# A change to a kernel

A Trainium2 kernel in raw Bass for eight cores. Each change is traced through the code before it is run; then its result is given, and at the end why.

## The reference

~~~python
import numpy as np
import jax
import jax.numpy as jnp
def _softmax(x, axis=-1):
    return jax.nn.softmax(x, axis=axis)
def _gelu(x):
    return jax.nn.gelu(x, approximate=True)
def _silu(x):
    return jax.nn.silu(x)
def _sigmoid(x):
    return jax.nn.sigmoid(x)
def _layernorm(x, axis=-1, eps=1e-5):
    m = jnp.mean(x, axis=axis, keepdims=True)
    v = jnp.var(x, axis=axis, keepdims=True)
    return (x - m) / jnp.sqrt(v + eps)
def _scatter_add(tgt, idx, src, axis=0):
    return tgt.at[idx].add(src)
def _segment_sum(src, seg, n):
    return jax.ops.segment_sum(src, seg, n)
kernel_name = 'mk_prb_d1_jaxref_1024_9348d3'
def setup_inputs(seed: int = 0):
    np.random.seed(seed)
    _w = jnp.asarray
    def _L0_attn_setup():
        import jax, jax.numpy as jnp
        import numpy as np
        import math
        D_MODEL, N_HEADS, D_K, D_C, D_HR = (1024, 8, 128, 32, 32)
        B, S = (4, 2048)
        key = jax.random.key(seed)
        ks = jax.random.split(key, 17)
        def lin(k, fan_in, fan_out):
            lim = 1.0 / math.sqrt(fan_in)
            kw, kb = jax.random.split(k)
            W = jax.random.uniform(kw, (fan_in, fan_out), jnp.float32, -lim, lim)
            b = jax.random.uniform(kb, (fan_out,), jnp.float32, -lim, lim)
            return (W, b)
        W_DQ, b_DQ = lin(ks[0], D_MODEL, D_C)
        W_UQ, b_UQ = lin(ks[1], D_C, N_HEADS * D_K)
        W_DKV, b_DKV = lin(ks[2], D_MODEL, D_C)
        W_UK, b_UK = lin(ks[3], D_C, N_HEADS * D_K)
        W_UV, b_UV = lin(ks[4], D_C, N_HEADS * D_K)
        W_QR, b_QR = lin(ks[5], D_C, N_HEADS * D_HR)
        W_KR, b_KR = lin(ks[6], D_MODEL, D_HR)
        W_O, b_O = lin(ks[7], N_HEADS * D_K, D_MODEL)
        h_t = jax.random.normal(ks[8], (B, S, D_MODEL), jnp.float32)
        return {'h_t': h_t, 'W_DQ': W_DQ, 'b_DQ': b_DQ, 'W_UQ': W_UQ, 'b_UQ': b_UQ, 'W_DKV': W_DKV, 'b_DKV': b_DKV, 'W_UK': W_UK, 'b_UK': b_UK, 'W_UV': W_UV, 'b_UV': b_UV, 'W_QR': W_QR, 'b_QR': b_QR, 'W_KR': W_KR, 'b_KR': b_KR, 'W_O': W_O, 'b_O': b_O}
    _L0_attn_in = _L0_attn_setup()
    def _L0_ffn_setup():
        import jax, jax.numpy as jnp
        import numpy as np
        B, T, D, E, FF, K = (4, 1024, 1024, 8, 2048, 2)
        SINKHORN_ITERS = 3
        def _sinkhorn(log_alpha, iters=SINKHORN_ITERS):
            for _ in range(iters):
                log_alpha = log_alpha - jax.nn.logsumexp(log_alpha, axis=-1, keepdims=True)
                log_alpha = log_alpha - jax.nn.logsumexp(log_alpha, axis=-2, keepdims=True)
            gates = jnp.exp(log_alpha)
            return gates / (jnp.sum(gates, axis=-1, keepdims=True) + 1e-08)
        key = jax.random.key(seed)
        ks = jax.random.split(key, 7)
        scale = 0.02
        return {'x': jax.random.normal(ks[0], (B, T, D), dtype=jnp.float32), 'router_w': jax.random.normal(ks[1], (E, D), dtype=jnp.float32) * scale, 'router_b': jnp.zeros((E,), dtype=jnp.float32), 'temperature': jnp.ones((1,), dtype=jnp.float32) * 0.5, 'wg': jax.random.normal(ks[2], (E, D, FF), dtype=jnp.float32) * scale, 'wp': jax.random.normal(ks[3], (E, D, FF), dtype=jnp.float32) * scale, 'wo': jax.random.normal(ks[4], (E, FF, D), dtype=jnp.float32) * scale}
    _L0_ffn_in = _L0_ffn_setup()
    _d = {
        "L0_attn_h_t": _L0_attn_in["h_t"],
        "L0_attn_W_DQ": _L0_attn_in["W_DQ"],
        "L0_attn_b_DQ": _L0_attn_in["b_DQ"],
        "L0_attn_W_UQ": _L0_attn_in["W_UQ"],
        "L0_attn_b_UQ": _L0_attn_in["b_UQ"],
        "L0_attn_W_DKV": _L0_attn_in["W_DKV"],
        "L0_attn_b_DKV": _L0_attn_in["b_DKV"],
        "L0_attn_W_UK": _L0_attn_in["W_UK"],
        "L0_attn_b_UK": _L0_attn_in["b_UK"],
        "L0_attn_W_UV": _L0_attn_in["W_UV"],
        "L0_attn_b_UV": _L0_attn_in["b_UV"],
        "L0_attn_W_QR": _L0_attn_in["W_QR"],
        "L0_attn_b_QR": _L0_attn_in["b_QR"],
        "L0_attn_W_KR": _L0_attn_in["W_KR"],
        "L0_attn_b_KR": _L0_attn_in["b_KR"],
        "L0_attn_W_O": _L0_attn_in["W_O"],
        "L0_attn_b_O": _L0_attn_in["b_O"],
        "L0_ffn_router_w": _L0_ffn_in["router_w"],
        "L0_ffn_router_b": _L0_ffn_in["router_b"],
        "L0_ffn_temperature": _L0_ffn_in["temperature"],
        "L0_ffn_wg": _L0_ffn_in["wg"],
        "L0_ffn_wp": _L0_ffn_in["wp"],
        "L0_ffn_wo": _L0_ffn_in["wo"],
    }
    _x0 = _d["L0_attn_h_t"]
    _d["L0_attn_h_t"] = jax.random.normal(jax.random.fold_in(jax.random.key(seed), 1), (8, 2048, 1024), dtype=_x0.dtype)
    del _x0
    return _d
def reference(L0_attn_h_t, L0_attn_W_DQ, L0_attn_b_DQ, L0_attn_W_UQ, L0_attn_b_UQ, L0_attn_W_DKV, L0_attn_b_DKV, L0_attn_W_UK, L0_attn_b_UK, L0_attn_W_UV, L0_attn_b_UV, L0_attn_W_QR, L0_attn_b_QR, L0_attn_W_KR, L0_attn_b_KR, L0_attn_W_O, L0_attn_b_O, L0_ffn_router_w, L0_ffn_router_b, L0_ffn_temperature, L0_ffn_wg, L0_ffn_wp, L0_ffn_wo):
    def _L0_attn_ref(h_t, W_DQ, b_DQ, W_UQ, b_UQ, W_DKV, b_DKV, W_UK, b_UK, W_UV, b_UV, W_QR, b_QR, W_KR, b_KR, W_O, b_O):
        import jax, jax.numpy as jnp
        import numpy as np
        import math
        D_MODEL, N_HEADS, D_K, D_C, D_HR = (1024, 8, 128, 32, 32)
        B, S = (4, 2048)
        b, s, _ = h_t.shape
        c_q = h_t @ W_DQ + b_DQ
        c_kv = h_t @ W_DKV + b_DKV
        q_c = (c_q @ W_UQ + b_UQ).reshape(b, s, N_HEADS, D_K).transpose(0, 2, 1, 3)
        k_c = (c_kv @ W_UK + b_UK).reshape(b, s, N_HEADS, D_K).transpose(0, 2, 1, 3)
        v_c = (c_kv @ W_UV + b_UV).reshape(b, s, N_HEADS, D_K).transpose(0, 2, 1, 3)
        q_r = (c_q @ W_QR + b_QR).reshape(b, s, N_HEADS, D_HR).transpose(0, 2, 1, 3)
        k_r = (h_t @ W_KR + b_KR)[:, None, :, :]
        k_r = jnp.broadcast_to(k_r, (b, N_HEADS, s, D_HR))
        q = jnp.concatenate([q_c, q_r], axis=-1)
        k = jnp.concatenate([k_c, k_r], axis=-1)
        scale = 1.0 / math.sqrt(D_K + D_HR)
        scores = jnp.einsum('bhsd,bhtd->bhst', q, k) * scale
        attn = jax.nn.softmax(scores, axis=-1)
        o = jnp.einsum('bhst,bhtd->bhsd', attn, v_c)
        o = o.transpose(0, 2, 1, 3).reshape(b, s, N_HEADS * D_K)
        return o @ W_O + b_O
    def _L0_ffn_ref(x, router_w, router_b, temperature, wg, wp, wo):
        import jax, jax.numpy as jnp
        import numpy as np
        B, T, D, E, FF, K = (4, 1024, 1024, 8, 2048, 2)
        SINKHORN_ITERS = 3
        def _sinkhorn(log_alpha, iters=SINKHORN_ITERS):
            for _ in range(iters):
                log_alpha = log_alpha - jax.nn.logsumexp(log_alpha, axis=-1, keepdims=True)
                log_alpha = log_alpha - jax.nn.logsumexp(log_alpha, axis=-2, keepdims=True)
            gates = jnp.exp(log_alpha)
            return gates / (jnp.sum(gates, axis=-1, keepdims=True) + 1e-08)
        temp = jnp.maximum(temperature, 0.1)
        scores = (jnp.einsum('btd,ed->bte', x, router_w) + router_b) / temp
        gates = _sinkhorn(scores)
        topk_vals, topk_idx = jax.lax.top_k(gates, K)
        topk_gates = topk_vals / (jnp.sum(topk_vals, axis=-1, keepdims=True) + 1e-08)
        g = jax.nn.relu(jnp.einsum('btd,edf->btef', x, wg))
        p = jnp.einsum('btd,edf->btef', x, wp)
        all_out = jnp.einsum('btef,efd->bted', g * p, wo)
        gathered = jnp.take_along_axis(all_out, topk_idx[..., None], axis=2)
        expert_out = jnp.sum(gathered * topk_gates[..., None], axis=2)
        return x + expert_out
    x = L0_attn_h_t
    xn = _layernorm(x, axis=-1)
    x = x + _L0_attn_ref(xn, L0_attn_W_DQ, L0_attn_b_DQ, L0_attn_W_UQ, L0_attn_b_UQ, L0_attn_W_DKV, L0_attn_b_DKV, L0_attn_W_UK, L0_attn_b_UK, L0_attn_W_UV, L0_attn_b_UV, L0_attn_W_QR, L0_attn_b_QR, L0_attn_W_KR, L0_attn_b_KR, L0_attn_W_O, L0_attn_b_O) + _L0_ffn_ref(xn, L0_ffn_router_w, L0_ffn_router_b, L0_ffn_temperature, L0_ffn_wg, L0_ffn_wp, L0_ffn_wo)
    return x
~~~

## The kernel

This version passes the check below. Parts that the changes do not touch are left out, as marked.

~~~python
import math
import contextlib
import numpy as np
import ml_dtypes
import concourse.bass as bass
import concourse.mybir as mybir
F32 = mybir.dt.float32
BF16 = mybir.dt.bfloat16
F16 = mybir.dt.float16
I32 = mybir.dt.int32
AF = mybir.ActivationFunctionType
ALU = mybir.AluOpType
AX = mybir.AxisListType
D = 1024
# ... lines 15 to 18 left out
E = 8
FF = 2048
EPS = 1e-5
SC = 1.0 / math.sqrt(DK + DHR)
CAP = 544
# ... lines 24 to 36 stand in the diff
             + ["t_pre", "t_tr", "t_pj", "t_tm", "t_q", "t_s", "t_pv", "t_uz", "t_gt", "t_wp",
# ... lines 38 to 44 stand in the diff
GPOS = {"A1": 0, "A2": 1, "P1": 2, "P2": 3, "A3": 4, "P3": 5, "A4": 6}
GLEN = 7
A5POS = 3 * GLEN
RKPOS = A5POS + 10
LSPOS = RKPOS + 6
def gate_steps(n):
    out = []
    if n < 3 * GLEN:
        for nm, o in GPOS.items():
            if n % GLEN == o:
                out.append((nm, n // GLEN))
    if n == A5POS:
        out.append(("A5", 0))
    if n == RKPOS:
        out.append(("RK", 0))
    if n == LSPOS:
        out.append(("LS", 0))
# ... lines 62 to 64 left out
    nv = len([x for x in V_TILES if x <= i])
    return nv, i + 1 - nv
UNIT_OF = {_e: _e + 1 for _e in range(7)}
# ... lines 68 to 73 stand in the diff
    if e not in UNIT_OF:
        return []
    return list(range(K1 if e == 0 else 0, 16))
def next_unit(e):
    return UNIT_OF.get(e + 1)
def projected(e, ft):
    if e % 2 == 0 or ft not in YFT:
        return []
    i = 4 * (e // 2) + 2 * YFT.index(ft)
    return [i, i + 1]
def plan():
    where, before, last, order = {}, {}, {}, [0, 1, 2, 3]
    def use(u, allowed):
        k = [x for x in order if x in allowed][0]
        order.remove(k)
        order.append(k)
# ... lines 90 to 108 left out
        for ft in range(16):
# ... lines 110 to 127 left out
def freed(use):
# ... lines 129 to 151 left out
    if k == "G":
        return "s_relu", 16 * i + use[2] + 1
    if k == "P":
        return "v_h", 16 * i + use[2] + 1
    if JORD[use[2]] == 4:
        return "v_er", 2 * i + 1
    return "v_ea", 5 * i + use[2] + 1
def build_nc(T):
    NT = T // 128
    NB = T // 512
    WHERE, BEFORE = plan()
    nc = bass.Bass("TRN2", target_bir_lowering=False)
    dx = nc.dram_tensor("x", [T, D], F32, kind="ExternalInput").ap()
    dy = nc.dram_tensor("y", [T, D], F32, kind="ExternalOutput").ap()
    dw = {}
    for nm, shp in [("wo_attn", [H * DK, D]), ("wg", [E, D, FF]), ("wp", [E, D, FF]), ("wexp", [E, FF, D]),
# ... lines 168 to 177 stand in the diff
        for nm, shp, dt in [
            ("cb", [128, 512], BF16), ("cf", [128, KW], F32), ("tok", [128, NT, 1], F32), ("io", [128, 5], F16), ("rb16", [128, 2 * NT], F16),
            ("wcat", [128, 8, 104], BF16),
            ("rbB", [128, 8], F32), ("tmpB", [128, 4], F32), ("epsc", [128, 1], F32),
            ("P96", [128, T], BF16), ("kk2", [128, T], BF16), ("ckt", [128, NT, 32], BF16),
            ("Gt", [128, 8, 64], BF16), ("gcst", [128, 8], BF16), ("wpr", [128, 2, D], BF16), ("c0", [1, D], BF16),
            ("qt", [128, 2, 2, 512], BF16), ("Eb", [128, 4, 1024], BF16),
            ("ucp", [128, 512], F32), ("zcp", [128, 512], F32), ("rz", [128, 512], F32),
# ... lines 186 to 193 stand in the diff
            ("rl", [128, 2, CAP], BF16),
        ]:
            S[nm] = en(nc.sbuf_tensor("s_" + nm, shp, dt)).ap()
        pb = en(nc.psum_tensor("psum8", [128, 4096], F32)).ap()
        pbf = pb.bitcast(BF16)
        m = {s: en(nc.semaphore("sem_" + s)) for s in SEM_NAMES}
# ... lines 200 to 202 left out
        for q, nm in enumerate(("eyeb", "onesb", "ltri")):
# ... lines 204 to 206 left out
        S["ec"] = S["cf"][:, KE:KE + 24].rearrange("p (k e) -> p k e", k=3)
        S["bcat"] = S["cf"][0:96, KB:KB + 1]
# ... lines 209 to 217 stand in the diff
        xbk = [S["xT"][:, :, 0:512], S["Eb"].rearrange("p a b -> p (a b)")[:, 0:4096].rearrange(
            "p (c t) -> p c t", c=8)]
        pre = S["yg"].rearrange("p a b -> p (a b)").bitcast(BF16)
# ... lines 221 to 224 left out
        lav = S["la"].rearrange("p (i e) -> p i e", e=8)
        gexv = S["gex"].rearrange("p (i e) -> p i e", e=8)
# ... lines 227 to 230 left out
        oh1 = S["oh"][:, 0, :].rearrange("p (i e) -> p i e", e=8)
        oh2 = S["oh"][:, 1, :].rearrange("p (i e) -> p i e", e=8)
        obh = S["yg"].rearrange("p a b -> p (a b)").bitcast(F16)[:, 0:4096].rearrange("p (b j) -> p b j", j=32)
# ... lines 234 to 238 left out
        gk = S["gk"].rearrange("p (i e) -> p i e", e=8)
# ... lines 240 to 258 left out
        def _(q):
# ... lines 260 to 263 left out
            q.dma_start(out=S["cb"], in_=dw["pb"]).then_inc(m["qc"], 16)
            q.dma_start(out=S["cf"], in_=dw["pk"][:, 0:KW]).then_inc(m["qc2"], 16)
            q.dma_start(out=wst, in_=dw["pk"][:, KW:KF].rearrange("p (k w) -> p k w", k=3)).then_inc(m["qc2"], 16)
            for i in range(2, XSLOTS):
                load_x(i)
# ... lines 269 to 280 stand in the diff
                    i = 4 * b + k
                    q.dma_start(out=yg[k], in_=dy[i * 128:(i + 1) * 128, :]).then_inc(m["al%d" % k], 16)
                for k in range(4):
                    i = 4 * b + k
                    q.wait_ge(m["v_y"], i + 1)
                    q.dma_start(out=dy[i * 128:(i + 1) * 128, :], in_=yg[k]).then_inc(m["as"], 16)
            q.wait_ge(m["yi"], 16 * NT)
            q.wait_ge(m["as"], 16 * NT)
            q.wait_ge(m["sc"], 80 * E)
            q.wait_ge(m["v_fl"], 1)
            bad = q.value_load(S["fl"][0:1, 1:2])
            with q.If(bad > 0):
                q.wait_ge(m["r_sl"], 8)
                q.dma_start(out=dxs2.rearrange("(j p) d -> p j d", p=128),
                            in_=rzr.unsqueeze(1).broadcast_to([128, E * REG // 128, D])).then_inc(m["r_z"], 16)
# ... lines 296 to 300 left out
                for b in range(E * 4):
# ... lines 302 to 305 left out
                    for j in range(4):
                        n = 4 * b + j
                        q.wait_ge(m["r_so"], n + 1)
                        q.dma_start(out=dor2[n * 128:(n + 1) * 128, :], in_=S["yg"][:, 0, :]).then_inc(m["r_st"], 16)
                for i in range(NT):
# ... lines 311 to 314 left out
                    q.dma_start(out=dy[i * 128:(i + 1) * 128, :], in_=rgx[:, 0, :]).then_inc(m["r_y"], 16)
                q.wait_ge(m["r_y"], 16 * NT)
        @block.gpsimd
        def _(g):
            g.memset(warm, 0.0).then_inc(m["p_wm"], 1)
            g.dma_start(out=pre[0:33, 0:4096], in_=dw["pw"]).then_inc(m["qk"], 16)
            g.dma_start(out=S["c0"], in_=dw["bo"].rearrange("(o d) -> o d", o=1)).then_inc(m["qk"], 16)
            g.dma_start(out=S["Gt"][64:97, :, 32:64], in_=dw["pq"].rearrange("p (h c) -> p h c", h=8)).then_inc(m["qk"], 16)
            def load_w(e, i):
                w = NW * e + i
                dst = ring[:, w % NW, :]
                if i < 8:
                    hf, gp, ch = i // 4, (i % 4) // 2, i % 2
                    if e >= 1:
                        g.wait_ge(m["t_p" if gp else "t_g"], 16 * (e - 1) + 8 * hf + 8)
                    src = dw["wp" if gp else "wg"][e, :, hf * 1024:(hf + 1) * 1024]
                    g.dma_start(out=dst.rearrange("p (c f) -> p c f", c=4),
                                in_=src.rearrange("(p c) f -> p c f", c=8)[:, 4 * ch:4 * ch + 4, :]).then_inc(m["w%d" % i], 16)
                else:
                    k = i - 8
                    if e >= 1:
                        if k < 3:
                            g.wait_ge(m["t_wf"], 3 * (e - 1) + k + 1)
                        else:
                            g.wait_ge(m["t_o"], 5 * e)
# ... lines 340 to 370 stand in the diff
                        g.wait_ge(m["yg%d" % j], 16 * (e + 1))
                g.wait_ge(m["v_ea"], 5 * e + q + 1)
                j = JORD[q]
                r = 128 if j < 4 else 32
                off = bass.IndirectOffsetOnAxis(ap=S["lsts"][0:r, 5 * e + j:5 * e + j + 1], axis=0)
                g.indirect_dma_start(out=dy, out_offset=off, in_=yg[j][0:r, :], in_offset=None,
                                     bounds_check=T - 1, oob_is_err=False).then_inc(m["sc"], 16)
            for i in range(NT):
                g.wait_ge(m["s_xn"], i + 1)
                g.tensor_scalar(xin[:, i % XSLOTS, :], xin[:, i % XSLOTS, :], S["rsd"][:, i, 1:2], S["nmr"][:, i:i + 1],
                                ALU.mult, ALU.add).then_inc(m["p_r"], 1)
                if i == 0:
                    g.wait_ge(m["qc"], 16)
                    g.tensor_copy(iobj, iob.unsqueeze(2).broadcast_to([128, 128, 32])).then_inc(m["p_mv"], 1)
                if i == 12:
                    g.wait_ge(m["x3"], 32)
                    load_w(0, 0)
                    load_w(0, 1)
            g.wait_ge(m["w0"], 16)
            load_w(0, 2)
            g.wait_ge(m["w1"], 16)
            load_w(0, 3)
            g.wait_ge(m["w2"], 16)
            g.wait_ge(m["yi"], 16 * NT)
            load_w(0, 4)
            load_w(0, 5)
            g.wait_ge(m["t_pj"], NB)
            g.wait_ge(m["v_tk"], 1)
            g.wait_ge(m["v_t"], 18)
            g.tensor_tensor(oev.rearrange("p (k i) e -> p k i e", k=2),
                            S["oh"].rearrange("p k (i e) -> p k i e", e=8),
                            S["tok"].unsqueeze(1).broadcast_to([128, 2, NT, 8]), ALU.mult).then_inc(m["p_mv"], 1)
            g.wait_ge(m["p_mv"], 2)
            g.wait_ge(m["v_g"], 40)
            g.tensor_tensor(obv[:, 0:NT, :].rearrange("p j (e a) -> p j e a", a=5),
# ... lines 406 to 431 stand in the diff
                if e + 1 < E:
                    for i in range(8, NW):
                        load_w(e + 1, i)
            g.wait_ge(m["v_fl"], 1)
            bad = g.value_load(S["fl"][0:1, 1:2])
            with g.If(bad > 0):
                g.wait_ge(m["r_z"], 16)
                for i in range(NT):
                    g.wait_ge(m["r_xn"], i + 1)
                    for k in range(2):
                        g.indirect_dma_start(out=dxs2, out_offset=bass.IndirectOffsetOnAxis(ap=rsl[:, k, i:i + 1], axis=0),
                                             in_=rxn, in_offset=None).then_inc(m["r_sc"], 16)
                for b in range(E * 4):
# ... lines 445 to 458 left out
                g.wait_ge(m["r_st"], 16 * E * 16)
                for i in range(NT):
                    if i >= 1:
                        g.wait_ge(m["r_vy"], i)
                    for k in range(2):
                        g.indirect_dma_start(out=rgg[:, k, :], out_offset=None, in_=dor2,
                                             in_offset=bass.IndirectOffsetOnAxis(ap=rsl[:, k, i:i + 1], axis=0)
                                             ).then_inc(m["r_g"], 16)
                    g.wait_ge(m["r_x"], 16 * (NT + i + 1))
                    g.tensor_scalar(rgx[:, 0, :], rgx[:, 0, :], S["rsd"][:, i, 1:2], S["nmr"][:, i:i + 1],
                                    ALU.mult, ALU.add).then_inc(m["r_pr"], 1)
        @block.tensor
        def _(t):
# ... lines 472 to 474 left out
            def prep_transposes():
                t.wait_ge(m["qk"], 3 * 16)
# ... lines 477 to 685 left out
            def up(e, ft, i, nm, sem):
                k = take((nm, e, ft))
                for c in range(8):
# ... lines 689 to 691 left out
                    wt = ring[:, wi, :].rearrange("p (c f) -> p c f", c=4)
# ... lines 693 to 696 left out
            def down(e, q):
                k = take(("O", e, q))
                j = JORD[q]
                for f in range(16):
# ... lines 701 to 704 left out
                    wt = ring[:, 8 + f // 4, :].rearrange("p (f d) -> p f d", f=4)
# ... lines 706 to 712 left out
            def down_rest(e, q):
                k = take(("O", e, q))
                for f4 in range(4):
                    wt = ring[:, 8 + f4, :].rearrange("p (f d) -> p f d", f=4)
# ... lines 717 to 761 left out
            with t.If(bad > 0):
                for b in range(E * 4):
# ... lines 764 to 771 left out
                    for ft in range(16):
# ... lines 773 to 777 left out
                        for i, sem in ((0, "r_tg"), (1, "r_tp")):
                            wt = rwc[:, i, :].rearrange("p (c f) -> p c f", c=8)
# ... lines 780 to 785 left out
                    for j in range(4):
# ... lines 787 to 789 left out
                        for f in range(16):
                            wt = rwc[:, 2 + f // 4, :].rearrange("p (f d) -> p f d", f=4)
# ... lines 792 to 834 left out
        def _(v):
# ... lines 836 to 961 left out
                done(v.tensor_tensor(S["selb"].rearrange("p (i e) -> p i e", e=8), oh1, oh2, ALU.add))
# ... lines 963 to 975 left out
            def ranks_of(k):
                o = k * 1024
                v.wait_ge(m["t_gt"], 10)
                rk = pb[:, o:o + 128].rearrange("p (i e) -> p i e", e=8)
                v.tensor_tensor(gexv, oh1, rk, ALU.mult).then_inc(m["v_g"], 1)
                v.tensor_tensor(lav, oh2, rk, ALU.mult).then_inc(m["v_g"], 1)
                v.tensor_copy(S["rk"], pb[:, o:o + 128]).then_inc(m["v_t"], 1)
                v.reduce_max(gs[0:1, 0, 7:8], pb[0:1, o + 512:o + 520], axis=AX.X).then_inc(m["v_t"], 1)
                r, a = S["rab"][:, 0], S["rab"][:, 1]
                v.wait_ge(m["v_g"], 32)
                v.reduce_sum(r[:, 0, :].unsqueeze(2), gexv, axis=AX.X).then_inc(m["v_g"], 1)
                v.reduce_sum(r[:, 1, :].unsqueeze(2), lav, axis=AX.X).then_inc(m["v_g"], 1)
                v.wait_ge(m["v_t"], 27)
                v.tensor_copy(S["fl"][0:1, 0:1], gs[0:1, 0, 7:8]).then_inc(m["v_t"], 1)
                v.wait_ge(m["v_g"], 34)
                v.tensor_scalar(a, r, 128.0, None, ALU.is_ge).then_inc(m["v_g"], 1)
                for q in range(3):
                    v.wait_ge(m["v_g"], 35 + q)
                    v.scalar_tensor_tensor(a, r, 128.0 * (q + 2), a, ALU.is_ge, ALU.add).then_inc(m["v_g"], 1)
# ... lines 995 to 1004 left out
                v.tensor_tensor(obh, iobj, rb.unsqueeze(1).broadcast_to([128, 128, 2 * NT]), ALU.is_equal
                                ).then_inc(m["v_ob"], 1)
                v.wait_ge(m["v_g"], 40)
                v.tensor_tensor(obv[:, NT:2 * NT, :].rearrange("p j (e a) -> p j e a", a=5),
                                oev[:, NT:2 * NT, :].unsqueeze(3).broadcast_to([128, NT, 8, 5]),
                                oa[:, NT:2 * NT, :].unsqueeze(2).broadcast_to([128, NT, 8, 5]), ALU.mult
                                ).then_inc(m["v_ob"], 1)
            def lists_of(k):
                o = k * 1024
                v.wait_ge(m["t_gt"], 11)
                v.tensor_scalar(S["lst"], pb[:, o:o + 40], -1.0, 0.0, ALU.add, ALU.max).then_inc(m["v_ls"], 1)
            def scatter_lists(k):
                o = k * 1024
                v.tensor_scalar(S["lz"], pb[:, o:o + 40], 0.0, float(2 * T), ALU.is_equal, ALU.mult).then_inc(m["v_ls"], 1)
# ... lines 1019 to 1029 stand in the diff
            def copy_unit(u):
                v.wait_ge(m["t_pv"], 16 * (u + 1))
                v.wait_ge(m["v_un"], u)
# ... lines 1033 to 1035 left out
            def finish_unit(u):
# ... lines 1037 to 1039 left out
                else:
                    v.wait_ge(m["s_uz"], 2)
                v.reciprocal(S["rz"], S["zcp"]).then_inc(m["v_rz"], 1)
                v.wait_ge(m["v_rz"], 2 * u + 1)
                v.tensor_tensor(S["un"][:, gg, qb * 512:(qb + 1) * 512], S["ucp"], S["rz"], ALU.mult
                                ).then_inc(m["v_un"], 1)
                v.reduce_max(S["zst"][:, u:u + 1], S["zcp"], axis=AX.X)
                v.tensor_reduce(S["zst"][:, 8 + u:9 + u], S["zcp"], axis=AX.X, op=ALU.min).then_inc(m["v_rz"], 1)
            def add_expert(e, q):
# ... lines 1049 to 1061 stand in the diff
                    v.scalar_tensor_tensor(yt, rs[0:32, :], w, yt, ALU.mult, ALU.add).then_inc(m["v_er"], 1)
                    v.wait_ge(m["v_er"], 2 * e + 2)
                    v.scalar_tensor_tensor(yt, rs[32:64, :], w, yt, ALU.mult, ALU.add).then_inc(m["v_ea"], 1)
            def add_projection(i):
                v.wait_ge(m["al%d" % (i % 4)], 16 * (i // 4 + 1))
                v.wait_ge(m["t_y"], i + 1)
                v.tensor_tensor(yg[i % 4], yg[i % 4], slot(WHERE[("Y", i)]), ALU.add).then_inc(m["v_y"], 1)
            def gating(n2):
                for nm, it in gate_steps(n2):
                    if nm == "A1":
                        v.wait_ge(m["s_g"], 4 * it + 1)
                        v.reduce_sum(gs[:, :, 1:2], gexv, axis=AX.X).then_inc(m["v_g"], 1)
                    if nm == "A2":
                        v.wait_ge(m["s_g"], 4 * it + 2)
                        v.tensor_tensor(lav, lav, gs[:, :, 2:3].broadcast_to([128, NT, 8]), ALU.subtract
                                        ).then_inc(m["v_g"], 1)
                        v.wait_ge(m["v_g"], 10 * it + 4)
                        v.reduce_max(cs[:, 0, :], laT, axis=AX.X).then_inc(m["v_g"], 1)
                    if nm == "P1":
                        o = WHERE[(nm, it)] * 1024
                        v.wait_ge(m["t_gt"], 3 * it + 1)
                        v.reduce_max(gs[0:8, 0, 3:4], pb[0:8, o:o + 128], axis=AX.X).then_inc(m["v_g"], 1)
                        v.wait_ge(m["v_g"], 10 * it + 6)
                        v.tensor_scalar(cs[0:8, 1, :], S["eyef"][0:8, 0:8], gs[0:8, 0, 3:4], None, ALU.mult
                                        ).then_inc(m["v_g"], 1)
                    if nm == "P2":
                        o = WHERE[(nm, it)] * 1024
                        v.wait_ge(m["t_gt"], 3 * it + 2)
                        v.tensor_tensor(lav, lav, pb[:, o:o + 8].unsqueeze(1).broadcast_to([128, NT, 8]),
                                        ALU.subtract).then_inc(m["v_g"], 1)
                    if nm == "A3":
                        v.wait_ge(m["s_g"], 4 * it + 3)
                        v.reduce_sum(cs[:, 2, :], gexT, axis=AX.X).then_inc(m["v_g"], 1)
                    if nm == "A4":
                        v.wait_ge(m["s_g"], 4 * it + 4)
                        v.tensor_tensor(lav, lav, cs[:, 3, :].unsqueeze(1).broadcast_to([128, NT, 8]),
                                        ALU.subtract).then_inc(m["v_g"], 1)
                        if it < 2:
# ... lines 1100 to 1105 stand in the diff
                        lists_of(WHERE[(nm, it)])
            def weights(i):
                k = WHERE[("W", i)]
                v.wait_ge(m["t_wp"], i + 1)
                if i < 2:
                    v.tensor_copy(S["wpr"][:, i, :], slot(k)).then_inc(m["v_pre"], 1)
                else:
                    v.wait_ge(m["qk"], 3 * 16)
                    for dh in range(2):
                        v.tensor_tensor(S["c0"][:, dh * 512:(dh + 1) * 512], bank(2 * k + dh)[0:1, :],
                                        S["c0"][:, dh * 512:(dh + 1) * 512], ALU.add).then_inc(m["v_pre"], 1)
# ... lines 1117 to 1132 left out
            def range_sums():
                v.reduce_max(cs[:, 0, 0:1], S["zst"][:, 0:8], axis=AX.X).then_inc(m["v_zf"], 1)
                v.tensor_reduce(cs[:, 0, 1:2], S["zst"][:, 8:16], axis=AX.X, op=ALU.min).then_inc(m["v_zf"], 1)
# ... lines 1136 to 1139 left out
                v.tensor_tensor(cs[:, 0, 3:4], cs[:, 0, 0:1], cs[:, 0, 2:3], ALU.add).then_inc(m["v_zf"], 1)
            def set_flag():
                v.tensor_scalar(gs[0:1, 0, 6:7], gs[0:1, 0, 7:8], float(CAP), None, ALU.is_gt).then_inc(m["v_fl2"], 1)
                v.wait_ge(m["t_zf"], 1)
                v.wait_ge(m["v_fl2"], 2)
# ... lines 1145 to 1153 stand in the diff
                    n = 16 * e + ft
                    v.wait_ge(m["s_relu"], n + 1)
                    v.wait_ge(m["t_p"], n + 1)
                    v.tensor_tensor(hT[:, ft, :].rearrange("p (a b) -> p a b", a=2),
                                    S["rl"][:, n % 2, :].rearrange("p (a b) -> p a b", a=2),
                                    slot(k).rearrange("p (a b) -> p a b", a=2)[:, :, 0:HC], ALU.mult
                                    ).then_inc(m["v_h"], 1)
                    if e == 0 and ft in WFT:
                        weights(WFT.index(ft))
                    for i in projected(e, ft):
                        add_projection(i)
                    if e + 1 == E and ft == 10:
                        range_sums()
                for q in range(5):
                    add_expert(e, q)
                    if q == 2 and next_unit(e) is not None:
                        evac_q(next_unit(e), WHERE[("Q", next_unit(e))])
# ... lines 1171 to 1176 stand in the diff
                        copy_unit(UNIT_OF[e])
                    if q == 2 and e in UNIT_OF:
                        finish_unit(UNIT_OF[e])
            v.wait_ge(m["v_fl"], 1)
            bad = v.value_load(S["fl"][0:1, 1:2])
            with v.If(bad > 0):
                v.wait_ge(m["sc"], 80 * E)
                v.memset(rzr, 0.0).then_inc(m["r_sl"], 1)
                v.memset(rrl, 1.0).then_inc(m["r_sl"], 1)
                v.tensor_tensor(gk, S["rk"].rearrange("p (i e) -> p i e", e=8),
                                S["ec"][:, 2:3, :].broadcast_to([128, NT, 8]), ALU.add).then_inc(m["r_sl"], 1)
                v.wait_ge(m["r_sl"], 3)
                v.tensor_tensor(gexv, oh1, gk, ALU.mult).then_inc(m["r_sl"], 1)
                v.tensor_tensor(lav, oh2, gk, ALU.mult).then_inc(m["r_sl"], 1)
                v.wait_ge(m["r_sl"], 5)
                v.reduce_sum(gs[:, :, 0:1], gexv, axis=AX.X).then_inc(m["r_sl"], 1)
                v.reduce_sum(gs[:, :, 1:2], lav, axis=AX.X).then_inc(m["r_sl"], 1)
                v.wait_ge(m["r_sl"], 7)
                v.tensor_copy(rsl.rearrange("p k i -> p i k"), gs[:, :, 0:2]).then_inc(m["r_sl"], 1)
                for b in range(E * 4):
# ... lines 1197 to 1200 left out
                    for ft in range(16):
# ... lines 1202 to 1204 left out
                        v.tensor_tensor(hT[:, ft, 0:512], S["rl"][:, 0, 0:512], bank(1), ALU.mult).then_inc(m["r_vh"], 1)
                for i in range(NT):
                    for h in range(H):
# ... lines 1208 to 1212 left out
                        v.reduce_max(rst[:, 0:1], pb[:, 0:T], axis=AX.X).then_inc(m["r_vz"], 1)
                        v.wait_ge(m["r_vz"], 2 * n + 1)
                        v.tensor_scalar(rst[:, 1:2], rst[:, 0:1], -SC, None, ALU.mult).then_inc(m["r_vm"], 1)
# ... lines 1216 to 1239 left out
        def _(s):
# ... lines 1241 to 1276 left out
            def exp(n2):
# ... lines 1278 to 1280 left out
                s.activation(out=S["Eb"][:, n2 % 4, :], in_=slot(WHERE[("S", n2)]), func=AF.Exp, scale=SC
                             ).then_inc(m["s_ex"], 1)
            def gating(n2):
                for nm, it in gate_steps(n2):
                    if nm == "A1":
                        s.wait_ge(m["v_g"], 10 * it + 2)
                        s.activation(out=S["gex"], in_=S["la"], func=AF.Exp).then_inc(m["s_g"], 1)
                    if nm == "A2":
                        s.wait_ge(m["v_g"], 10 * it + 3)
                        s.activation(out=gs[:, :, 2:3].squeeze(2), in_=gs[:, :, 1:2].squeeze(2), func=AF.Ln
                                     ).then_inc(m["s_g"], 1)
                    if nm == "A3":
                        s.wait_ge(m["v_g"], 10 * it + 8)
                        s.activation(out=S["gex"], in_=S["la"], func=AF.Exp).then_inc(m["s_g"], 1)
                    if nm == "A4":
                        o = WHERE[("P3", it)] * 1024
                        s.wait_ge(m["t_gt"], 3 * it + 3)
                        s.activation(out=cs[:, 3, :], in_=pb[:, o:o + 8], func=AF.Ln).then_inc(m["s_g"], 1)
                    if nm == "A5":
                        s.wait_ge(m["v_g"], 30)
                        s.activation(out=S["gex"], in_=S["la"], func=AF.Exp).then_inc(m["s_g"], 1)
            for n2 in range(32 + 2 * K1):
                exp(n2)
                gating(n2)
                if n2 == 33:
                    s.wait_ge(m["t_pv"], 16)
                    s.activation(out=S["ucp"], in_=bank(6), func=AF.Copy).then_inc(m["s_uz"], 1)
                    s.activation(out=S["zcp"], in_=bank(7), func=AF.Copy).then_inc(m["s_uz"], 1)
            for e in range(E):
                u = UNIT_OF.get(e)
                kts = key_tiles(e)
                for ft in range(16):
                    k = WHERE[("G", e, ft)]
                    n = 16 * e + ft
                    s.wait_ge(m["t_g"], n + 1)
                    if n >= 2:
                        s.wait_ge(m["v_h"], n - 1)
                    s.activation(out=S["rl"][:, n % 2, :].rearrange("p (a b) -> p a b", a=2),
                                 in_=slot(k).rearrange("p (a b) -> p a b", a=2)[:, :, 0:HC], func=AF.Relu
                                 ).then_inc(m["s_relu"], 1)
                    if ft < len(kts):
                        exp(32 * u + 2 * kts[ft])
                        exp(32 * u + 2 * kts[ft] + 1)
                q = JORD.index(4)
# ... lines 1325 to 1330 stand in the diff
            with s.If(bad > 0):
                s.wait_ge(m["r_sl"], 8)
# ... lines 1333 to 1338 left out
                for b in range(E * 4):
# ... lines 1340 to 1345 left out
                    for j in range(4):
# ... lines 1347 to 1350 left out
                        s.activation(out=S["yg"][:, 0, :], in_=pb[:, 2 * 512:4 * 512], func=AF.Copy).then_inc(m["r_so"], 1)
# ... lines 1352 to 1390 left out
def kernel(**inputs):
    from concourse.bass_utils import run_bass_kernel_spmd
    x = np.asarray(inputs["L0_attn_h_t"], np.float32)
    B, T, _ = x.shape
# ... lines 1395 to 1398 left out
~~~

## The check

Each version is built for the chip and then run in the instruction-level simulator with its race detector on. The run must end, and the outputs must be finite and agree with the reference within bounds. A version can fail by a data race, a semaphore race, a deadlock, NaN or inf, wrong values, a read of memory that it has not written, or a refusal by the build. The simulator fills memory that was never written with NaN and refuses most reads of bytes that still belong to an earlier tile.

## Change 1, to the kernel above

~~~diff
--- before.py
+++ after.py
@@ -24,13 +24,13 @@
 HC = CAP // 2
 REG = 2048
 ZMAX = 1e25
-ROWS = E * CAP
+RW = D + 2 * E
 NW = 12
 KB, KR, KT, KE, KV, KP, KI, KO, KW = 0, 1, 9, 10, 34, 50, 51, 179, 307
 KF = KW + 768
 BF = ml_dtypes.bfloat16
 XSLOTS = 12
-SEM_NAMES = (["qc", "qk", "qwo", "qc2", "xw", "xs", "yi", "wt", "wl", "sc", "as"]
+SEM_NAMES = (["qc", "qk", "qwo", "qc2", "xw", "xs", "yi", "wt", "sc", "as"]
              + ["x%d" % i for i in range(XSLOTS)]
              + ["al%d" % i for i in range(4)] + ["yg%d" % i for i in range(5)]
              + ["w%d" % i for i in range(NW)]
@@ -38,7 +38,7 @@
                 "t_x", "t_g", "t_p", "t_o", "t_wf", "t_y",
                 "v_pre", "v_st", "v_nm", "v_tr", "v_tm", "v_q", "v_uz", "v_rz", "v_un", "v_g", "v_t",
                 "v_h", "v_x", "v_ea", "v_y", "v_wt",  "v_zf", "v_wc", "v_rt", "v_ob", "v_ls", "p_mv", "p_wm", "v_tk", "s_tr", "v_fl", "v_fl2", "t_zf",
-                "s_sd", "s_xn", "s_pj", "s_ex", "s_g", "s_relu", "s_uz", "v_er", "s_rs", "p_r"]
+                "s_sd", "s_xn", "s_pj", "s_ex", "s_g", "s_relu", "s_uz", "v_er", "v_wl", "s_rs", "p_r"]
              + ["r_z", "r_x", "r_xn", "r_sc", "r_sl", "r_xs", "r_w", "r_wo", "r_tx", "r_vx", "r_tg", "r_tp", "r_sr", "r_vh",
                 "r_to", "r_so", "r_st", "r_tq", "r_vq", "r_ts", "r_vm", "r_se", "r_te", "r_ve", "r_tu", "r_vz",
                 "r_vu", "r_tn", "r_vn", "r_ty", "r_g", "r_pr", "r_vc", "r_vy", "r_y"])
@@ -68,6 +68,7 @@
 K1 = 8
 JORD = (0, 4, 1, 2, 3)
 XAT = ((0, 1), (), (2, 3), (4,), ())
+GFT = ((1, 2, 3, 4, 5), (10, 11, 12, 13, 14))
 WFT = (7, 8, 9)
 YFT = (5, 6)
 def key_tiles(e):
@@ -168,10 +169,9 @@
                     ("pw", [33, 4 * D]), ("pq", [33, H * DHR]), ("bo", [D]), ("pk", [128, KF])]:
         dw[nm] = nc.dram_tensor(nm, shp, F32, kind="ExternalInput").ap()
     dw["pb"] = nc.dram_tensor("pb", [128, 512], BF16, kind="ExternalInput").ap()
-    dxn = nc.dram_tensor("xn_rows", [T, D], BF16, kind="Internal").ap()
+    dxn = nc.dram_tensor("xn_rows", [T, RW], BF16, kind="Internal").ap()
     dxs2 = nc.dram_tensor("xs_all", [E * REG, D], BF16, kind="Internal").ap()
     dor2 = nc.dram_tensor("out_all", [E * REG, D], F32, kind="Internal").ap()
-    dwt = nc.dram_tensor("w_rows", [T, E], F32, kind="Internal").ap()
     with contextlib.ExitStack() as stack:
         en = stack.enter_context
         S = {}
@@ -186,8 +186,8 @@
             ("un", [128, 2, T], BF16), ("zst", [128, 16], F32),
             ("bst", [128, 4, 12], F32), ("mv", [128, NT, 2], F32), ("rsd", [128, NT, 2], F32), ("nmr", [128, NT], F32),
             ("la", [128, 128], F32), ("gex", [128, 128], F32), ("gs", [128, 16, 8], F32), ("cs", [128, 4, 8], F32),
-            ("oh", [128, 2, 128], F32), ("gk", [128, 128], F32), ("selb", [128, 128], BF16), ("rk", [128, 128], F32),
-            ("lst", [128, 40], I32), ("lsts", [128, 40], I32), ("lz", [128, 40], F32), ("wl", [128, 2, 5, E], F32),
+            ("oh", [128, 2, 128], F32), ("gk", [128, 128], F32), ("wr", [128, 128], F32), ("selb", [128, 128], BF16), ("rk", [128, 128], F32),
+            ("lst", [128, 40], I32), ("lsts", [128, 40], I32), ("lz", [128, 40], F32), ("wl", [128, 2, 5], F32),
             ("rab", [128, 2, 2, NT], F32), ("w12", [128, 2, NT], F32), ("cnt", [128, 8], BF16), ("fl", [1, 4], I32),
             ("xT", [128, 8, CAP], BF16), ("yg", [128, 4, D], F32),
             ("moe", [128, 16 * D], BF16), ("ring", [128, NW, 4096], BF16),
@@ -209,9 +209,10 @@
         wst = S["un"][:, 1, :].bitcast(F32)[:, 0:768].rearrange("p (k w) -> p k w", k=3)
         xn = S["moe"].rearrange("p (i d) -> p i d", i=NT)
         hT = S["moe"][:, 0:16 * CAP].rearrange("p (f t) -> p f t", f=16)
-        xsb = S["moe"][:, 16 * CAP:16 * CAP + 5 * D].rearrange("p (j d) -> p j d", j=5)
+        xsb = S["moe"][:, 16 * CAP:16 * CAP + 5 * RW].rearrange("p (j d) -> p j d", j=5)
+        xsw = S["moe"][:, 16 * CAP:16 * CAP + 5 * RW].bitcast(F32).rearrange("p (j d) -> p j d", j=5)[:, :, D // 2:]
         yg = [S["yg"][:, j, :] for j in range(4)]
-        yg.append(S["moe"][:, 16 * CAP + 5 * D:16 * CAP + 7 * D].bitcast(F32))
+        yg.append(S["moe"][:, 16 * CAP + 5 * RW:16 * CAP + 5 * RW + 2 * D].bitcast(F32))
         rs = S["moe"][0:64, 16 * CAP:16 * CAP + 2 * D].bitcast(F32)
         WO = ring[:, 8:10, :].rearrange("p a (c d) -> p (a c) d", d=D)
         xin = ring[:, 4:10, :].rearrange("p a b -> p (a b)").bitcast(F32).rearrange("p (s d) -> p s d", s=XSLOTS)
@@ -269,12 +270,13 @@
             for i in range(NT):
                 q.wait_ge(m["p_r"], i + 1)
                 q.dma_start(out=dy[i * 128:(i + 1) * 128, :], in_=xin[:, i % XSLOTS, :]).then_inc(m["yi"], 16)
-                q.dma_start(out=dxn[i * 128:(i + 1) * 128, :], in_=xn[:, i, :]).then_inc(m["xw"], 16)
+                q.dma_start(out=dxn[i * 128:(i + 1) * 128, 0:D], in_=xn[:, i, :]).then_inc(m["xw"], 16)
                 if i + XSLOTS < NT:
                     q.wait_ge(m["yi"], 16 * (i + 1))
                     load_x(i + XSLOTS)
             q.wait_ge(m["v_wt"], 3)
-            q.dma_start(out=dwt.rearrange("(i p) e -> p i e", p=128), in_=gexv).then_inc(m["wt"], 16)
+            q.dma_start(out=dxn.rearrange("(i p) w -> p i w", p=128)[:, :, D:RW],
+                        in_=S["wr"].bitcast(BF16).rearrange("p (i w) -> p i w", i=NT)).then_inc(m["wt"], 16)
             for b in range(NB):
                 q.wait_ge(m["sc"], 80 * (2 * b + 1))
                 for k in range(4):
@@ -340,31 +342,25 @@
                     src = dw["wexp"][e, k * 512:(k + 1) * 512, :]
                     g.dma_start(out=dst.rearrange("p (f d) -> p f d", f=4),
                                 in_=src.rearrange("(f p) d -> p f d", p=128)).then_inc(m["w%d" % i], 16)
-            def gather_x(e):
-                if e >= 1:
+            def gather_x(e, j):
+                if j == 0 and e >= 1:
                     g.wait_ge(m["t_x"], 5 * e)
-                if e >= 2:
+                if j == 0 and e >= 2:
                     g.wait_ge(m["v_ea"], 5 * (e - 2) + 2)
-                for j in range(5):
-                    r = 128 if j < 4 else 32
-                    g.indirect_dma_start(out=xsb[0:r, j, :], out_offset=None, in_=dxn,
-                                         in_offset=bass.IndirectOffsetOnAxis(ap=S["lst"][0:r, 5 * e + j:5 * e + j + 1], axis=0)
-                                         ).then_inc(m["xs"], 16)
-            def gather_y(e):
-                if e >= 1:
+                r = 128 if j < 4 else 32
+                off = bass.IndirectOffsetOnAxis(ap=S["lst"][0:r, 5 * e + j:5 * e + j + 1], axis=0)
+                g.indirect_dma_start(out=xsb[0:r, j, :], out_offset=None, in_=dxn, in_offset=off
+                                     ).then_inc(m["xs"], 16)
+            def gather_y(e, q):
+                if q == 0 and e >= 1:
                     g.wait_ge(m["sc"], 80 * e)
-                if e % 2 == 1:
+                if q == 0 and e % 2 == 1:
                     g.wait_ge(m["as"], 64 * (e // 2 + 1))
-                for j in JORD:
-                    r = 128 if j < 4 else 32
-                    off = bass.IndirectOffsetOnAxis(ap=S["lst"][0:r, 5 * e + j:5 * e + j + 1], axis=0)
-                    g.indirect_dma_start(out=S["wl"][0:r, e % 2, j, :], out_offset=None, in_=dwt, in_offset=off
-                                         ).then_inc(m["wl"], 16)
-                for j in JORD:
-                    r = 128 if j < 4 else 32
-                    off = bass.IndirectOffsetOnAxis(ap=S["lst"][0:r, 5 * e + j:5 * e + j + 1], axis=0)
-                    g.indirect_dma_start(out=yg[j][0:r, :], out_offset=None, in_=dy, in_offset=off
-                                         ).then_inc(m["yg%d" % j], 16)
+                j = JORD[q]
+                r = 128 if j < 4 else 32
+                off = bass.IndirectOffsetOnAxis(ap=S["lst"][0:r, 5 * e + j:5 * e + j + 1], axis=0)
+                g.indirect_dma_start(out=yg[j][0:r, :], out_offset=None, in_=dy, in_offset=off
+                                     ).then_inc(m["yg%d" % j], 16)
             def scatter_y(e, q):
                 if q == 0:
                     for j in range(5):
@@ -406,26 +402,34 @@
                             oev[:, 0:NT, :].unsqueeze(3).broadcast_to([128, NT, 8, 5]),
                             oa[:, 0:NT, :].unsqueeze(2).broadcast_to([128, NT, 8, 5]), ALU.mult).then_inc(m["p_mv"], 1)
             g.wait_ge(m["xw"], NT * 16)
+            g.wait_ge(m["wt"], 16)
             g.wait_ge(m["v_ls"], 1)
-            gather_x(0)
+            for j in range(5):
+                gather_x(0, j)
             g.dma_start(out=WO, in_=dw["wo_attn"].rearrange("(c p) d -> p c d", p=128)).then_inc(m["qwo"], 16)
             load_w(0, 6)
             load_w(0, 7)
             load_w(0, 10)
             load_w(0, 11)
-            g.wait_ge(m["t_wp"], 3)
-            load_w(0, 8)
-            load_w(0, 9)
-            g.wait_ge(m["wt"], 16)
-            g.wait_ge(m["v_ls"], 3)
-            gather_y(0)
             for e in range(E):
+                xft, yft = (GFT[1], GFT[0]) if e in (2, 4, 6) else GFT
+                for ft in range(16):
+                    if ft == 8 and e + 1 < E:
+                        for i in range(4):
+                            load_w(e + 1, i)
+                    if e == 0 and ft == 9:
+                        g.wait_ge(m["t_wp"], 3)
+                        load_w(0, 8)
+                        load_w(0, 9)
+                        g.wait_ge(m["v_ls"], 3)
+                    if ft in xft and e + 1 < E:
+                        g.wait_ge(m["t_g"], 16 * e + ft)
+                        gather_x(e + 1, xft.index(ft))
+                    if ft in yft:
+                        g.wait_ge(m["t_g"], 16 * e + ft)
+                        gather_y(e, yft.index(ft))
                 if e + 1 < E:
-                    gather_x(e + 1)
-                if e >= 1:
-                    gather_y(e)
-                if e + 1 < E:
-                    for i in range(8):
+                    for i in range(4, 8):
                         load_w(e + 1, i)
                 for q in range(5):
                     scatter_y(e, q)
@@ -1019,11 +1023,13 @@
                 v.wait_ge(m["v_ls"], 2)
                 v.scalar_tensor_tensor(S["lsts"], pb[:, o:o + 40], -1.0, S["lz"], ALU.add, ALU.add).then_inc(m["v_ls"], 1)
             def weight_rows():
-                for k, (oh, dst) in enumerate(((oh1, gexv), (oh2, lav))):
+                wr = S["wr"].rearrange("p (i e) -> p i e", e=8)
+                v.wait_ge(m["v_t"], 25)
+                for k, (oh, dst) in enumerate(((oh1, wr), (oh2, gk))):
                     v.tensor_tensor(dst, oh, S["w12"][:, k, :].unsqueeze(2).broadcast_to([128, NT, 8]), ALU.mult
                                     ).then_inc(m["v_wt"], 1)
                 v.wait_ge(m["v_wt"], 2)
-                v.tensor_tensor(gexv, gexv, lav, ALU.add).then_inc(m["v_wt"], 1)
+                v.tensor_tensor(wr, wr, gk, ALU.add).then_inc(m["v_wt"], 1)
             def evac_q(u, k):
                 v.wait_ge(m["t_q"], u + 1)
                 v.tensor_copy(S["qt"][:, u % 2, :, :].rearrange("p a b -> p (a b)"), slot(k)).then_inc(m["v_q"], 1)
@@ -1049,13 +1055,13 @@
                 j = JORD[q]
                 ps = slot(WHERE[("O", e, q)])
                 v.wait_ge(m["t_o"], 5 * e + q + 1)
-                v.wait_ge(m["wl"], 80 * (e + 1))
+                v.wait_ge(m["v_wl"], 2 * e + 2)
                 v.wait_ge(m["yg%d" % j], 16 * (e + 1))
                 if j < 4:
-                    v.scalar_tensor_tensor(yg[j], ps, S["wl"][:, e % 2, j, e:e + 1], yg[j], ALU.mult, ALU.add
+                    v.scalar_tensor_tensor(yg[j], ps, S["wl"][:, e % 2, j:j + 1], yg[j], ALU.mult, ALU.add
                                            ).then_inc(m["v_ea"], 1)
                 else:
-                    w, yt = S["wl"][0:32, e % 2, j, e:e + 1], yg[j][0:32, :]
+                    w, yt = S["wl"][0:32, e % 2, j:j + 1], yg[j][0:32, :]
                     v.wait_ge(m["s_rs"], e + 1)
                     v.tensor_tensor(rs, rs, ps[0:64, :], ALU.add).then_inc(m["v_er"], 1)
                     v.wait_ge(m["v_er"], 2 * e + 1)
@@ -1100,6 +1106,7 @@
                             d1(it + 1)
                     if nm == "A5":
                         top2()
+                        weight_rows()
                     if nm == "RK":
                         ranks_of(WHERE[(nm, it)])
                     if nm == "LS":
@@ -1145,9 +1152,12 @@
                 v.tensor_tensor(gs[0:1, 0, 5:6], gs[0:1, 0, 6:7], bank(6)[0:1, 0:1], ALU.add).then_inc(m["v_fl2"], 1)
                 v.wait_ge(m["v_fl2"], 3)
                 v.tensor_scalar(S["fl"][0:1, 1:2], gs[0:1, 0, 5:6], 1.0, None, ALU.min).then_inc(m["v_fl"], 1)
+            def slot_weights(e):
+                v.tensor_copy(S["wl"][:, e % 2, 0:4].unsqueeze(2), xsw[:, 0:4, e:e + 1]).then_inc(m["v_wl"], 1)
+                v.tensor_copy(S["wl"][0:32, e % 2, 4:5], xsw[0:32, 4, e:e + 1]).then_inc(m["v_wl"], 1)
             for j in range(5):
                 evac_rows(0, j)
-            weight_rows()
+            slot_weights(0)
             for e in range(E):
                 for ft in range(16):
                     k = WHERE[("P", e, ft)]
@@ -1171,6 +1181,8 @@
                     if e + 1 < E:
                         for j in XAT[q]:
                             evac_rows(e + 1, j)
+                            if j == 0:
+                                slot_weights(e + 1)
                     elif q == 0:
                         set_flag()
                     if q == 0 and e in UNIT_OF:
@@ -1325,6 +1337,7 @@
                 s.wait_ge(m["t_o"], 5 * e + q + 1)
                 if e + 1 < E:
                     s.wait_ge(m["t_x"], 5 * (e + 1) + 2)
+                    s.wait_ge(m["v_wl"], 2 * (e + 2))
                 s.activation(out=rs, in_=slot(WHERE[("O", e, q)])[64:128, :], func=AF.Copy).then_inc(m["s_rs"], 1)
             s.wait_ge(m["v_fl"], 1)
             bad = s.value_load(S["fl"][0:1, 1:2])
~~~

### Trace

1. Hunks in order.
 - Constants: `ROWS` goes; `RW = D + 2 * E` = 1040.
 - Semaphores: `wl` goes, `v_wl` comes. `GFT` is new.
 - DRAM: `dxn` is [T, 1040]; `dwt` goes.
 - SBUF: `wr` [128,128] F32 is added; `wl` shrinks to [128,2,5].
 - Views: `xsb` has pitch 1040, `xsw` is its F32 weight tail, `yg[4]` moves.
 - Sync: the row store goes to columns 0:D; the weight store goes to D:RW.
 - Pool: `gather_x(e, j)` and `gather_y(e, q)` are single gathers placed by ft and gated on `t_g`. `load_w(e+1, 0..3)` moves to ft 8, and `load_w(0, 8)`, `load_w(0, 9)` move to ft 9.
 - Vector: `weight_rows` runs at A5 with `wr` and `gk`; `slot_weights` is new; `add_expert` waits on `v_wl`.
 - Scalar: the `rs` copy also waits on `v_wl`.

2. Space. In bytes per partition:
 - `cb` to `epsc`: 1024+1228+64+10+64+1664+32+16+4 = 4106.
 - `P96`, `kk2`, `ckt`, `Gt`, `gcst`, `wpr`, `c0`: 16400, running total 20506.
 - `qt`, `Eb`, `ucp`, `zcp`, `rz`: 18432, total 38938.
 - `un`, `zst`, `bst`, `mv`, `rsd`, `nmr`: 8768, total 47706.
 - `la`, `gex`, `gs`, `cs`: 1664, total 49370.
 - `oh`, `gk`, `wr`, `selb`, `rk`: 2816, total 52186.
 - `lst`, `lsts`, `lz`, `wl`: 520. `rab`, `w12`, `cnt`, `fl`: 416. Total 53122.
 - `xT` 8704, `yg` 16384, `moe` 32768, `ring` 98304, `rl` 2176: total 211458.
 The Trainium skill's SBUF page gives about 208 KiB usable, which is about 212,800. The margin is about 1,400 bytes, more than small padding of the odd-sized tensors takes. It fits.

3. Views. `xsb` covers `moe` elements 8704 to 13904, and `yg[4]` covers 13904 to 15952 of 16384. Both start on 4 bytes. `xsw` bitcasts 5200 to 2600 F32, 520 per j, and `[D // 2:]` leaves 8. The copy shapes are [128,4,1] to [128,4,1] and [32,1] to [32,1], all SBUF F32 on VectorE, so they are legal.

4. Are the weight bytes written before they are gathered? `wr` has 16 tiles of 8 F32, or 16 bf16 units each, which matches D:RW. Sync waits `v_wt` 3, and the DMA raises `wt` to 16. Pool waits `xw` 256 and `wt` 16 before `gather_x(0, j)`. All 1040 columns of `dxn` are written by then.

5. Does that new wait close a cycle? `v_wt` reaches 3 at A5 (step 21), before `v_ls` 1 (step 37), which Pool already awaits. Sync's earlier stores need `p_r` 16, which Pool gives in its first loop. No cycle shows.

6. Does `weight_rows` at A5 see finished operands? `ranks_of` waits `v_t` 27 after two more increments of its own, so `top2` ends at 25. `wait_ge(m["v_t"], 25)` covers `oh1`, `oh2`, `w12` and any `gk` use that `done` counts. The in-place sum waits `v_wt` 2. `gexv` and `lav`, which `ranks_of` uses, are no longer written here. The body of `top2` is left out, and so are its uses of `gk`.

7. Pool order for e = 0: x gathers at ft 1 to 5, loads at ft 8 on `t_g`/`t_p` 8, `t_wp` 3 at ft 9, y gathers at ft 10 to 14. PE reaches `t_wp` 3 around ft 9 without needing anything Pool issues later. For e = 3: x at 1 to 5, while y at 10 waits `as` 128. The projections happen at ft 5 and 6 (`YFT`), so `as` can arrive. For e = 4: y at 1 to 5 waits `sc` 320, already issued; x at 10 to 14. For e = 7: y only. `load_w(e+1, 4..7)` waits 16e+16, which PE reaches without those tiles. No hang appears.

8. `slot_weights(e)` and the counts: `v_wl` is 2 after expert 0 and 2(e+2) after `slot_weights(e+1)`. `add_expert(e)` waits 2e+2. The scalar copy to `rs` (`moe` 8704 to 10752) covers the j = 0 tail at 9728 to 9744. It waits `v_wl` 2(e+2), so that tail has been read. The j = 1 tail at 10768 lies beyond `rs`. That hazard is ordered.

9. The other writer of those tails is the next `gather_x`. What holds it behind the `slot_weights` read? A middle trip, e = 3: `gather_x(4, 0)` waits `t_x` 20 and `v_ea` 5*2+2 = 12. `v_ea` 12 is `add_expert(2, 1)`, which waited `s_rs` 3, and that copy waited `v_wl` 8, the value after `slot_weights(3)`. A chain exists.

10. The first trip, e = 0: `gather_x(1, 0)` has the guard `e >= 1`, giving `t_x` 5, but `j == 0 and e >= 2` is false, so there is no `v_ea` wait. The loop adds `t_g` 16*0+1 = 1. Neither is `v_wl`. The gather writes `xsb[0:128, 0, :]`, all 1040 columns, tail included.
 Vector's order is `evac_rows(0, 0..4)`, then `slot_weights(0)`, then the first product, which waits `s_relu` 1 and `t_p` 1. `t_x` 5 is raised by PE transposes, before the last evacuation.

11. Could `t_g` 1 imply that `slot_weights(0)` is complete? G(0,0) needs `xT`, so it may wait for the last evacuation. That increment fires before the two new copies. PE's own lines are partly left out, but the diff adds no `v_wl` wait to the tensor block. The next Vector increment after `slot_weights(0)` is `v_h` 1, which needs `s_relu` 1 and hence `t_g` 1 first. So no Vector event later than the copies can stand before `t_g` 1 without a deadlock. The bank releases taken by G(0,0) are limited in the same way.
 Scalar does not help: its first `v_wl` wait is in expert 0's down phase. The gathers with j = 1 to 4 wait `t_g` 2 to 5. Some of these may inherit order through `v_h` and bank reuse, but j = 0 does not.

12. So the read `xsw[:, 0:4, 0:1]` and the Pool DMA's write of `xsb[:, 0, :]` have no semaphore path between them. In time the copies probably finish first, since G(0,0) and DMA latency intervene, so values may be right. Order by likely duration is not an ordering. Before the change Vector never read `xsb`, and PE's reads were covered by `t_x`.

13. Remaining: is `xs` still sound with separated gathers? `gather_x(e+1, 0)` follows `t_x` 5(e+1), so all earlier `xs` counts were consumed, provided PE waits multiples of 80; that line is left out. Each `yg%d` has one DMA in flight. `wl` alternates by parity, and `slot_weights(e+1)` comes after `add_expert(e, 0)`, writing the other half.

14. Weighing. Space, shapes, waits and counts close, and no cycle is found. The one open item is expert 0's weight read against `gather_x(1, 0)`, unordered on every schedule. The forecast is a report by the race detector on the `moe` bytes of `xsb` slot 0, ahead of any wrong number. The remaining doubt is the PE waits left out.

Verdict before the run: it fails with a data race (chance of passing: 22 in 100).

### Result

The version produced NaN or inf.

~~~text
NonfiniteError: s_wr has 19 nan elements, 0.0579833984375%
~~~

## Trying a fix

The message names `s_wr` and 19 NaNs; 19 is 0.0579833984375% of 32768, which is 128 x 256: `wr` read as BF16, not its 16384 F32 values. The new weight store's `S["wr"].bitcast(BF16)` makes each low half a separate number; exponent bits all ones there read as NaN. Two weights per token give 4096 nonzero words, so about 4096/256 = 16 such halves are expected. The weights need not be wrong. The same slip stands in `gather_x`, which moves whole rows as BF16. A repair must move the rows as F32 throughout: a pair of finite BF16 values is also a finite F32, since the upper half holds the exponent. Rounding weights would lose precision. Step 10's unordered `gather_x(1, 0)` against `slot_weights(0)` is separate and needs a `v_wl` wait.

~~~diff
--- before.py
+++ after.py
@@ -170,5 +170,5 @@
         dw[nm] = nc.dram_tensor(nm, shp, F32, kind="ExternalInput").ap()
     dw["pb"] = nc.dram_tensor("pb", [128, 512], BF16, kind="ExternalInput").ap()
-    dxn = nc.dram_tensor("xn_rows", [T, RW], BF16, kind="Internal").ap()
+    dxn = nc.dram_tensor("xn_rows", [T, RW // 2], F32, kind="Internal").ap()
     dxs2 = nc.dram_tensor("xs_all", [E * REG, D], BF16, kind="Internal").ap()
     dor2 = nc.dram_tensor("out_all", [E * REG, D], F32, kind="Internal").ap()
@@ -211,5 +211,6 @@
         hT = S["moe"][:, 0:16 * CAP].rearrange("p (f t) -> p f t", f=16)
         xsb = S["moe"][:, 16 * CAP:16 * CAP + 5 * RW].rearrange("p (j d) -> p j d", j=5)
-        xsw = S["moe"][:, 16 * CAP:16 * CAP + 5 * RW].bitcast(F32).rearrange("p (j d) -> p j d", j=5)[:, :, D // 2:]
+        xsf = S["moe"][:, 16 * CAP:16 * CAP + 5 * RW].bitcast(F32).rearrange("p (j d) -> p j d", j=5)
+        xsw = xsf[:, :, D // 2:]
         yg = [S["yg"][:, j, :] for j in range(4)]
         yg.append(S["moe"][:, 16 * CAP + 5 * RW:16 * CAP + 5 * RW + 2 * D].bitcast(F32))
@@ -271,11 +272,11 @@
                 q.wait_ge(m["p_r"], i + 1)
                 q.dma_start(out=dy[i * 128:(i + 1) * 128, :], in_=xin[:, i % XSLOTS, :]).then_inc(m["yi"], 16)
-                q.dma_start(out=dxn[i * 128:(i + 1) * 128, 0:D], in_=xn[:, i, :]).then_inc(m["xw"], 16)
+                q.dma_start(out=dxn[i * 128:(i + 1) * 128, 0:D // 2], in_=xn[:, i, :].bitcast(F32)).then_inc(m["xw"], 16)
                 if i + XSLOTS < NT:
                     q.wait_ge(m["yi"], 16 * (i + 1))
                     load_x(i + XSLOTS)
             q.wait_ge(m["v_wt"], 3)
-            q.dma_start(out=dxn.rearrange("(i p) w -> p i w", p=128)[:, :, D:RW],
-                        in_=S["wr"].bitcast(BF16).rearrange("p (i w) -> p i w", i=NT)).then_inc(m["wt"], 16)
+            q.dma_start(out=dxn.rearrange("(i p) w -> p i w", p=128)[:, :, D // 2:RW // 2],
+                        in_=S["wr"].rearrange("p (i w) -> p i w", i=NT)).then_inc(m["wt"], 16)
             for b in range(NB):
                 q.wait_ge(m["sc"], 80 * (2 * b + 1))
@@ -346,9 +347,10 @@
                 if j == 0 and e >= 1:
                     g.wait_ge(m["t_x"], 5 * e)
+                    g.wait_ge(m["v_wl"], 2 * e)
                 if j == 0 and e >= 2:
                     g.wait_ge(m["v_ea"], 5 * (e - 2) + 2)
                 r = 128 if j < 4 else 32
                 off = bass.IndirectOffsetOnAxis(ap=S["lst"][0:r, 5 * e + j:5 * e + j + 1], axis=0)
-                g.indirect_dma_start(out=xsb[0:r, j, :], out_offset=None, in_=dxn, in_offset=off
+                g.indirect_dma_start(out=xsf[0:r, j, :], out_offset=None, in_=dxn, in_offset=off
                                      ).then_inc(m["xs"], 16)
             def gather_y(e, q):
~~~

Rows stay 2080 bytes, 512 F32 words of activations and 8 of weights, so stores and gathers see only finite numbers and `xsb` keeps its layout for the transposes. The `v_wl` wait of `2 * e` in `gather_x(e, 0)` orders the refill after `slot_weights(e - 1)`, which needs nothing later from Pool, so no cycle arises. The risk is a left-out use of `dxn` or a left-out wait on `xs` below the full 80 per expert; likely neither exists. Chance of passing: 77 in 100.

The patched version passed the check.

The patched version passed the check, so no NaN stops it now; it was not run on a chip. Its F32 typing moves the same bytes as before, and so only quiets the check. The try's "must move the rows as F32" is too strong: the version before the change passed with the weights in `dwt`, an F32 tensor of their own. No run tested the `v_wl` wait alone, so it is not proven that the check needs it. It delays `gather_x(1, 0)` until `slot_weights(0)` is done; from `gather_x(2, 0)` on, step 9's chain already orders the refill. The forecast's remark on `xs` waits was a guess at left-out lines.

## Why change 1 failed

The check judges a buffer under the dtype by which a DMA reads it, so mixed rows must travel under a type in which every word is finite. Before the change, F32 `gexv` went to F32 `dwt`, and `dxn` held only BF16 activations. For this fault only the checker objects: source and destination were both BF16, and the Trainium skill's DMA page calls a transfer a cast only when dtypes differ or the destination is float32r.

The trace in hindsight. Step 4 holds in what it states but missed the fault: "`wr` has 16 tiles of 8 F32, or 16 bf16 units each, which matches D:RW." It checked counts and arrival order, and assumed that a reinterpreting view is neutral. The printed `S["wr"].bitcast(BF16)` beside `("wr", [128, 128], F32)` showed that arbitrary mantissa bits would be read as floats, and the check lists NaN or inf among its failures. Step 3 closed `xsw` on shape, alignment, F32 operands and engine; no step asked what the 16 tail units of a gathered row look like as BF16.

Step 14 was false in calling the hazard "The one open item", since the dtype of the weight store was open too, and it ranked wrongly. The weight store precedes `gather_x(0, 0)`, hence also `gather_x(1, 0)`, so the NaN check is met before the hazard it named.

That second hazard, expert 0's `slot_weights` read against `gather_x(1, 0)`, was not reached by the failing run. The patched version orders it: `g.wait_ge(m["v_wl"], 2 * e)` waits for 2 at e = 1. The addition fits the hazard, but no message confirms it. The byte total 211458 recounts correctly.

To carry over. When a change moves data of one dtype under another, such as F32 words in BF16 rows, check every DMA of those bytes for the dtype under which a NaN-checking simulator reads them, besides shape, alignment and order.
